# A change to a kernel

A Trainium2 kernel in raw Bass. Each change is traced through the code before it is run; then its result is given, and at the end why.

## The inputs

From the reference program:

~~~python
kernel_name = 'mk_metaformer_d1_conv_nhwc128_r4_95fa12'
_drawn_inputs = setup_inputs
def setup_inputs(seed: int=0):
    np.random.seed(seed)
    _w = jnp.asarray
    def _rec_inputs():
        import jax
        import jax.numpy as jnp
        _gk = jax.random.key(seed)
        x = -0.000125 + 0.9999 * jax.random.normal(jax.random.fold_in(_gk, 1), (16, 32, 32, 32), jnp.float32)
        return x
    x = _rec_inputs()
    def _L0_conv_setup():
        import jax, jax.numpy as jnp
        import numpy as np
        N, C, H, W = (16, 32, 32, 32)
        key = jax.random.key(seed)
        ks = jax.random.split(key, 11)
        u = lambda k, shape: jax.random.uniform(k, shape, jnp.float32, 0.1, 0.9)
        return {'x': jax.random.normal(ks[0], (N, C, H, W), jnp.float32), 'Wq': jax.random.normal(ks[1], (C, C), jnp.float32) / np.float32(np.sqrt(C)), 'Wk': jax.random.normal(ks[2], (C, C), jnp.float32) / np.float32(np.sqrt(C)), 'Wv': jax.random.normal(ks[3], (C, C), jnp.float32) / np.float32(np.sqrt(C)), 'rq': u(ks[4], (C, H, H)), 'rk': u(ks[5], (C, H, H)), 'rv': u(ks[6], (C, H, H)), 'Gq': u(ks[7], (1,)), 'Gk': u(ks[8], (1,)), 'Gv1': u(ks[9], (1,)), 'Gv2': u(ks[10], (1,))}
    _L0_conv_all = _L0_conv_setup()
    _L0_conv_in = {k: v for k, v in _L0_conv_all.items() if k in ('Wq', 'Wk', 'Wv', 'rq', 'rk', 'rv', 'Gq', 'Gk', 'Gv1', 'Gv2')}
    del _L0_conv_all
    def _L0_ffn_setup():
        import jax, jax.numpy as jnp
        import numpy as np
        BN_EPS = 1e-05
        key = jax.random.key(seed)
        k1, k2, k3 = jax.random.split(key, 3)
        B, T, I, H = (16, 512, 32, 32)
        x = jax.random.normal(k1, (B, T, I), dtype=jnp.float32)
        W = jax.random.normal(k2, (H, I), dtype=jnp.float32) * (1.0 / np.sqrt(I))
        V = jnp.linalg.qr(jax.random.normal(k3, (H, H), dtype=jnp.float32))[0]
        gamma = jnp.ones((H,), dtype=jnp.float32)
        beta = jnp.zeros((H,), dtype=jnp.float32)
        return {'x': x, 'W': W, 'V': V, 'gamma': gamma, 'beta': beta}
    _L0_ffn_all = _L0_ffn_setup()
    _L0_ffn_in = {k: v for k, v in _L0_ffn_all.items() if k in ('W', 'V', 'gamma', 'beta')}
    del _L0_ffn_all
    return {'x': x, 'L0_conv_Wq': _L0_conv_in['Wq'], 'L0_conv_Wk': _L0_conv_in['Wk'], 'L0_conv_Wv': _L0_conv_in['Wv'], 'L0_conv_rq': _L0_conv_in['rq'], 'L0_conv_rk': _L0_conv_in['rk'], 'L0_conv_rv': _L0_conv_in['rv'], 'L0_conv_Gq': _L0_conv_in['Gq'], 'L0_conv_Gk': _L0_conv_in['Gk'], 'L0_conv_Gv1': _L0_conv_in['Gv1'], 'L0_conv_Gv2': _L0_conv_in['Gv2'], 'L0_ffn_W': _L0_ffn_in['W'], 'L0_ffn_V': _L0_ffn_in['V'], 'L0_ffn_gamma': _L0_ffn_in['gamma'], 'L0_ffn_beta': _L0_ffn_in['beta']}
def setup_inputs(seed=0):
    import zlib
    import numpy as np
    out = dict(_drawn_inputs(seed))
    spreads = {'L0_ffn_gamma': (1.0, 0.6), 'L0_ffn_beta': (0.0, 0.456)}
    factors = {'L0_conv_rq': 3.801, 'L0_conv_rk': 6.431}
    for name, (base, spread) in spreads.items():
        noise = np.random.default_rng([zlib.crc32(name.encode()), seed]).standard_normal(out[name].shape)
        drawn = base * np.exp(spread * noise) if base else spread * noise
        out[name] = jnp.asarray(drawn.astype(out[name].dtype))
    for name, factor in factors.items():
        out[name] = (out[name] * factor).astype(out[name].dtype)
    return out
~~~

## The kernel

This version passes the check below. Parts that the changes do not touch are left out, as marked.

~~~python
from contextlib import ExitStack
import concourse.bass as bass
from concourse import mybir
P = 128
G = 4
Q = 4
C = 32
COLS = Q * C * C
IMG = C * C
BANK = 512
ROWS = 4
STREAMS = 4
SEG = C // STREAMS
GROUPS = SEG // ROWS
UNITS = 2 * Q
HALF = C // 2
PIECES4 = C // ROWS
CHUNKS = 4
RUN = 2
# ... lines 20 to 22 left out
LN_PARTS = [(0, 0, 16), (0, 16, 16), (1, 0, 32), (2, 0, 32), (3, 0, 32)]
ON_DVE = [(0, 3), (1, 1), (1, 3), (2, 1), (2, 3)]
PIECES = [(0, 4), (4, 2), (6, 2)]
# ... lines 26 to 36 left out
def metaformer_kernel(nc, x, Wq, Wk, Wv, rq, rk, rv, Gq, Gk, Gv1, Gv2, W, V, gamma, beta, out):
    d = float(C) ** 0.5
    x_dram = x.rearrange("(q g) c i j -> q (g c) (i j)", g=G)
    out_dram = out.rearrange("(q g) c i j -> (g c) q (i j)", g=G)
    with ExitStack() as ctx:
        def sb(name, shape, dt=F32):
            return ctx.enter_context(nc.sbuf_tensor(name, shape, dt))
        def sem(name):
            return ctx.enter_context(nc.semaphore(name))
        spread4 = sb("spread4", [P, Q, G, IMG])
        xin = sb("xin", [P, Q, C, C])
        y_tile = sb("y_tile", [P, COLS])
        u_tile = sb("u_tile", [P, COLS])
        v_tile = sb("v_tile", [P, COLS])
# ... lines 51 to 58 stand in the diff
        x2 = u_tile[:, :].rearrange("p (q i j) -> p q i j", q=Q, i=C)
        x2n = y_tile[:, :].rearrange("p (q i j) -> p q i j", q=Q, i=C)
        result = x2n
        v_t = v_tile[:, :].rearrange("p (j g c) -> p j g c", j=C, g=G)
        states = v_tile[:, :].rearrange("p (i q c) -> p i q c", i=C, q=Q)
        rel = rel_tile[:, :].rearrange("p (b g i j) -> p b g i j", b=2, g=G, i=HALF)
# ... lines 65 to 71 stand in the diff
        r_in = att_tile[0:2 * C, 0:IMG]
        rv_in = att_tile[:, IMG:2 * IMG]
        rv_s = att_tile[:, 2 * IMG:3 * IMG].rearrange("p (i h) -> p i h", i=C)
        back = xin[:, :, :, :].rearrange("p q i j -> p (q i j)")
        square = sb("square", [P, 2, IMG])
        stat = sb("stat", [P, 4, Q, C])
        soft = sb("soft", [P, 2, CHUNKS, C])
        stat2 = sb("stat2", [P, 4, UNITS, HALF])
        warm = sb("warm", [P, 2, STREAMS, Q, C + 1])
        wsmall = sb("wsmall", [P, 5, C])
        wturned = sb("wturned", [P, 3, C])
        m_fac = sb("m_fac", [P, C])
        w_bd = sb("w_bd", [P, 3, P])
        r_fac = sb("r_fac", [P, C, C])
        rv_t = sb("rv_t", [P, C, C])
# ... lines 87 to 92 left out
        blank = sb("blank", [P, BANK], BF16)
        bn = sb("bn", [P, UNITS, 6])
# ... lines 95 to 100 left out
        bn_eps = sb("bn_eps", [P, 1])
        table_load = sb("table_load", [P, 1])
        diff = square[:, :, :].rearrange("p b (k m) -> p (b k) m", k=2)
        agreed = sb("agreed", [P, 1])
        diffsum = sb("diffsum", [P, 1])
        repeat_flag = sb("repeat_flag", [1, 1], I32)
        ps = ctx.enter_context(nc.psum_tensor("ps", [P, 8, BANK], F32))
        names = """x_in0 x_in1 x_in2 x_in3 x_in4 wqk_in w_in r_in_s rv_in gates_in gates2_in affine_in zeros average_set
        spread_zero0 spread_zero1 spread_zero2 spread_zero3 y_in0 y_in1 y_in2 y_in3 att_in0 att_in1
        nought_set eps1_set eps2_set bn_eps_set ones_set blank_set turned wv_set w_spread
        m_product m_set w_set r_product r_ready rv_scaled rv_set
# ... lines 112 to 118 stand in the diff
        diff_d diff_sum agreed agree_count flag
        f_marked f_start f_seeded f_preact f_state f_turned""".split()
        S = {n: sem(n) for n in names}
        block = ctx.enter_context(nc.Block())
        def bank(k):
            return ps[:, k, :]
        def group(g):
            return slice(C * g, C * (g + 1))
        SCORE_A, SCORE_B = 2, 0
        SIDE = [6, 7]
        R_BANK = 0
        EARLY_BANKS = [0, 1, 6, 7]
        EARLY = len(EARLY_BANKS)
        WSUM_BANK = [0, 4]
        WX_BANK = [2, 3]
        def wait_y(eng, q):
            if q in (1, 2):
                eng.wait_ge(S["y_ready_pool"], q)
# ... lines 137 to 152 stand in the diff
            return t[:, HALF * (k // Q):HALF * (k // Q + 1), k % Q, :]
        def side_bank(n):
            return bank(SIDE[n % 2])
        def ln_scale(eng, n, done):
            q, row, k = LN_PARTS[n]
            eng.tensor_tensor(y[:, q, row:row + k, :], centred[:, q, row:row + k, :],
                              stat[:, 3, q, row:row + k].unsqueeze(2).broadcast_to([P, k, C]),
                              ALU.mult).then_inc(S[done], 1)
        def round_row(t):
            return (t - WARM) % SEG
# ... lines 163 to 185 left out
        for t in range(1, ROUNDS):
            if t == 1 or round_row(t) % ROWS == 0:
# ... lines 188 to 190 left out
        def rec_bank(t, r):
            return 2 * r + round_row(t) // ROWS
        def rec_slot(t, r):
            k = round_row(t) % ROWS
            return ps[:, rec_bank(t, r), P * k:P * (k + 1)]
        def seed_place(n, r):
            t, k = SEEDS[n]
            row, at = SEG * r + round_row(t), round_row(t) % ROWS
            return (bank(rec_bank(t, r))[:, P * at:P * (at + k)],
                    wx[:, row:row + k, :].rearrange("p i m -> p (i m)"))
# ... lines 201 to 203 left out
        def wait_seeded(eng, n, r):
            if (n, r) in ACT_SEEDED:
                eng.wait_ge(S["seeded_act"], ACT_SEEDED.index((n, r)) + 1)
            else:
                eng.wait_ge(S["seeded"], DVE_SEEDED.index((n, r)) + 1)
# ... lines 209 to 211 left out
        def wait_added(eng, n, r):
            for own in (True, False):
                before = [k for k, a in enumerate([a for a in ADDS if added_on_dve(*a) == own]) if a[1] == r and a[0] <= n]
                if before:
                    eng.wait_ge(S["added_dve"] if own else S["added_pool"], before[-1] + 1)
        @block.sync
        def _(sp):
            def load_x(n):
                q, row, k = LN_PARTS[n]
                sp.dma_start(xin[:, q, row:row + k, :].rearrange("p i j -> p (i j)"),
                             x_dram[q][:, C * row:C * (row + k)]).then_inc(S[f"x_in{n}"], 16)
            def load_small(k, w, done):
                sp.dma_start(wsmall[:, k, :], bass.AP(w.tensor, 0, [[0, G], [C, C], [1, C]])).then_inc(S[done], 16)
# ... lines 225 to 240 stand in the diff
            load_small(4, Wq, "wqk_in")
            load_x(2)
            load_x(3)
            load_x(4)
            for k, a in enumerate((rq, rk)):
                sp.dma_start(r_in[group(k), :], a.rearrange("c h i -> c (h i)")).then_inc(S["r_in_s"], 16)
            load_gate(0, Gq, "gates_in")
            load_gate(1, Gk, "gates_in")
            load_small(0, Wv, "w_in")
            load_small(1, W, "w_in")
# ... lines 251 to 253 left out
            for k, a in enumerate((gamma, beta)):
                sp.dma_start(affine[:, k:k + 1], bass.AP(a.tensor, 0, [[0, G], [1, C], [1, 1]])).then_inc(S["affine_in"], 16)
# ... lines 256 to 259 left out
            for g in range(G):
                sp.dma_start(rv_in[group(g), :], rv.rearrange("c h i -> c (h i)")).then_inc(S["rv_in"], 16)
            for n in range(CHUNKS):
                spread_att(n)
            for n, row, k in STORES:
                for r in order(WARM):
                    wait_added(sp, n, r)
                    rows = slice(SEG * r + row, SEG * r + row + k)
                    sp.dma_start(out_dram[:, :, C * rows.start:C * rows.stop],
                                 result[:, :, rows, :].rearrange("p q i j -> p q (i j)")).then_inc(S["stored"], 16)
            sp.wait_ge(S["flag"], 1)
            repeat = sp.value_load(repeat_flag[0:1, 0:1], min_val=0, max_val=1)
            with sp.If(repeat == 1):
                sp.wait_ge(S["f_turned"], 2 * STREAMS * GROUPS)
                sp.dma_start(out_dram, result[:, :, :, :].rearrange("p q i j -> p q (i j)")).then_inc(S["stored"], 16)
                sp.wait_ge(S["stored"], STORED + 16)
            sp.wait_ge(S["stored"], STORED)
        def turn_back(row, k, r):
            rows = slice(SEG * r + row, SEG * r + row + k)
            at = P * (SEG * r + row)
            return nc.vector.transpose(back[:, at:at + P * k].rearrange("p (q i j) -> p i q j", q=Q, i=k),
                                       states[:, rows, :, :])
        def add_back(eng, row, k, r):
            rows = slice(SEG * r + row, SEG * r + row + k)
            at = P * (SEG * r + row)
            return eng.tensor_tensor(result[:, :, rows, :], back[:, at:at + P * k].rearrange("p (q i j) -> p q i j", q=Q, i=k),
                                     x2[:, :, rows, :], ALU.add)
        @block.gpsimd
        def _(pool):
            nc.gpsimd.memset(nought[:, :], 0.0).then_inc(S["nought_set"], 1)
            nc.gpsimd.memset(ln1_eps[:, :], LN1_EPS).then_inc(S["eps1_set"], 1)
            nc.gpsimd.memset(spread4[:, 0, 2:4, :], 0.0).then_inc(S["spread_zero0"], 1)
            nc.gpsimd.memset(spread4[:, 2, :, :], 0.0).then_inc(S["spread_zero2"], 1)
            nc.gpsimd.memset(spread4[:, 3, 0:2, :], 0.0).then_inc(S["spread_zero3"], 1)
            def ln_centre(n):
                q = LN_PARTS[n][0]
                pool.wait_ge(S["ln_sum"], n + 1)
                nc.gpsimd.tensor_scalar(stat[:, 1, q, :], stat[:, 0, q, :], 1.0 / C, None, ALU.mult).then_inc(S["ln_mean"], 1)
                pool.wait_ge(S["ln_mean"], q)
                nc.gpsimd.tensor_tensor(centred[:, q, :, :], xin[:, q, :, :], stat[:, 1, q, :].unsqueeze(2).broadcast_to([P, C, C]),
                                        ALU.subtract).then_inc(S["ln_centred"], 1)
            ln_centre(2)
            nc.gpsimd.memset(spread4[:, 3, 2:4, :], 0.0).then_inc(S["spread_zero3"], 1)
# ... lines 303 to 312 left out
            for g in range(G):
                nc.gpsimd.tensor_copy(w_bd[group(g), :, group(g)], wturned[group(g), :, :]).then_inc(S["w_set"], 1)
# ... lines 315 to 321 left out
            pool.wait_ge(S["zeros"], 2)
            for k in range(1 - G, G):
                nc.gpsimd.affine_select(out=average[:, :, :], in_=average[:, :, :], compare_op=ALU.not_equal,
                                        fill=1.0 / G, base=C * k, pattern=[[-C, G], [-1, C]],
                                        channel_multiplier=1).then_inc(S["average_set"], 1)
                pool.wait_ge(S["average_set"], k + G)
            def shift_scores(n):
                pool.wait_ge(S["score_max"], n + 1)
                nc.gpsimd.tensor_tensor(att_m[:, n, :, :], att_m[:, n, :, :],
                                        soft[:, 0, n, :].unsqueeze(2).broadcast_to([P, C, C]),
# ... lines 332 to 343 stand in the diff
            def centre(k):
                pool.wait_ge(S["t_sum"], k + 1)
                nc.gpsimd.tensor_scalar(stat2[:, 1, k, :], stat2[:, 0, k, :], 1.0 / C, None, ALU.mult).then_inc(S["t_mean"], 1)
                pool.wait_ge(S["t_mean"], k + 1)
                nc.gpsimd.tensor_tensor(unit(x2n, k), unit(x2, k), stat2[:, 1, k, :].unsqueeze(2).broadcast_to([P, HALF, C]),
                                        ALU.subtract).then_inc(S["t_centred"], 1)
            def scale(k):
                pool.wait_ge(S["t_rstd"], k + 1)
                pool.wait_ge(S["t_squared"], k + 1)
                nc.gpsimd.tensor_tensor(unit(x2n, k), unit(x2n, k), stat2[:, 3, k, :].unsqueeze(2).broadcast_to([P, HALF, C]),
# ... lines 354 to 371 stand in the diff
                    add_back(nc.gpsimd, *PIECES[n], r).then_inc(S["added_pool"], 1)
        @block.scalar
        def _(act):
            act.wait_ge(S["nought_set"], 1)
            nc.scalar.copy(spread4[:, 1, :, :], nought[:, 0:1].unsqueeze(2).broadcast_to([P, G, IMG])
                           ).then_inc(S["spread_zero1"], 1)
            nc.scalar.preload_act_table(ACT.Sqrt)
            def ln_square(n):
                q, row, k = LN_PARTS[n]
                if n < 2:
# ... lines 382 to 388 left out
                nc.scalar.activation(square[:, n % 2, 0:C * k], centred[:, q, row:row + k, :].rearrange("p i j -> p (i j)"),
                                     ACT.Square).then_inc(S["ln_squared"], 1)
            def ln_std(n):
                q, row, k = LN_PARTS[n]
                act.wait_ge(S["ln_sum2"], n + 1)
                act.wait_ge(S["eps1_set"], 1)
                nc.scalar.activation(stat[:, 3, q, row:row + k], stat[:, 2, q, row:row + k], ACT.Sqrt,
                                     bias=ln1_eps[:, :], scale=1.0 / C).then_inc(S["ln_std"], 1)
            def spread_out(k, at):
                act.wait_ge(S["gates_in"], 32)
                act.wait_ge(S["wqk_in"], 32)
                nc.scalar.activation(spread[group(k), :].rearrange("p (g c) -> p g c", g=G),
                                     wsmall[group(k), at, :].unsqueeze(1).broadcast_to([C, G, C]), ACT.Identity,
                                     scale=gates[group(k), k:k + 1]).then_inc(S["w_spread"], 1)
            def u_half(q, k):
                act.wait_ge(S["u_product"], 2 * q + k + 1)
                nc.scalar.copy(u_tile[:, IMG * q + BANK * k:IMG * q + BANK * (k + 1)], bank(SIDE[k])).then_inc(S["u_half"], 1)
            def rel_out(n):
                rows = slice(ROWS * (n % 4), ROWS * (n % 4 + 1))
                act.wait_ge(S["rel_product"], n + 1)
                nc.scalar.copy(rel[:, n // 4, :, rows, :], side_bank(n).rearrange("p (i g j) -> p g i j", i=ROWS, g=G)
                               ).then_inc(S["rel_ready"], 1)
            def score_exp(n):
                act.wait_ge(S["score_shifted"], n + 1)
                nc.scalar.activation(att_tile[:, IMG * n:IMG * (n + 1)], att_tile[:, IMG * n:IMG * (n + 1)], ACT.Exp
                                     ).then_inc(S["score_exp"], 1)
            def value_out(n):
                act.wait_ge(S["value_product"], n - EARLY + 1)
                nc.scalar.copy(v_tile[:, BANK * n:BANK * (n + 1)], bank(n)).then_inc(S["value_ready"], 1)
            def turn_y(q):
                wait_y(act, q)
                if q == 2:
# ... lines 421 to 427 stand in the diff
            ln_square(1)
            ln_std(0)
            ln_std(1)
            ln_square(2)
            turn_y(0)
            ln_std(2)
            u_half(0, 0)
            u_half(0, 1)
            spread_out(0, 4)
            spread_out(1, 3)
# ... lines 438 to 448 left out
            nc.scalar.mul(r_fac[:, :, :], ps[:, R_BANK:R_BANK + 2, :].rearrange("p b (h i) -> p i (b h)", i=C), 1.0 / d
# ... lines 450 to 460 left out
            nc.scalar.activation(first_beta, ps[:, 3, 0:1], ACT.Identity, bias=affine[:, 1:2], scale=0.5).then_inc(S["first_beta"], 1)
            act.wait_ge(S["rv_in"], 16 * G)
            nc.scalar.mul(rv_s, rv_in.rearrange("p (h i) -> p i h", h=C), gates[:, 3:4]).then_inc(S["rv_scaled"], 1)
            nc.scalar.preload_act_table(ACT.Exp)
            for n in range(PIECES4):
                rel_out(n)
            score_exp(0)
            score_exp(1)
            value_out(4)
            value_out(5)
            value_out(6)
            value_out(7)
            score_exp(2)
# ... lines 474 to 483 stand in the diff
                                     unit(x2n, k), ACT.Square).then_inc(S["t_squared"], 1)
            def t_std(k):
                act.wait_ge(S["t_sum2"], k + 1)
                act.wait_ge(S["eps2_set"], 1)
                nc.scalar.activation(stat2[:, 3, k, :], stat2[:, 2, k, :], ACT.Sqrt,
# ... lines 489 to 515 stand in the diff
            wx_out(7)
            act.wait_ge(S["bn_var"], 1)
            act.wait_ge(S["bn_eps_set"], 1)
            nc.scalar.activation(std, ps[:, 7, 1:2], ACT.Sqrt, bias=bn_eps[:, :]).then_inc(S["bn_std"], 1)
            nc.scalar.activation(table_load[:, :], bn_eps[:, :], ACT.Sigmoid)
            act.wait_ge(S["bn_shift"], 1)
            def act_seeds(n):
                for m, r in ACT_SEEDED:
                    if m == n:
                        if rec_bank(SEEDS[n][0], r) == WARM_BANK:
                            act.wait_ge(S["warmed"], 1)
                        out, rows = seed_place(n, r)
                        nc.scalar.activation(out, rows, ACT.Identity, bias=shift, scale=scl
# ... lines 529 to 531 left out
            for t in range(ROUNDS):
                for r in order(t):
                    if t == 0:
                        nc.scalar.activation(state_out(t, r), wx_q[:, SEG * r + round_row(t), :, :],
                                             ACT.Sigmoid, bias=first_shift, scale=scl).then_inc(S["state"], 1)
# ... lines 537 to 553 left out
        def _(dve):
            nc.vector.memset(spread4[:, 0, 0:2, :], 0.0).then_inc(S["spread_zero0"], 1)
            def ln_sum(n):
                q, row, k = LN_PARTS[n]
                rows = slice(row, row + k)
                dve.wait_ge(S[f"x_in{n}"], 16)
                nc.vector.tensor_reduce(stat[:, 0, q, rows], xin[:, q, rows, :], AX_X, ALU.add).then_inc(S["ln_sum"], 1)
            def ln_centre(n):
                q, row, k = LN_PARTS[n]
                rows = slice(row, row + k)
                dve.wait_ge(S["ln_sum"], n + 1)
                nc.vector.scalar_tensor_tensor(out=centred[:, q, rows, :],
                                               in0=stat[:, 0, q, rows].unsqueeze(2).broadcast_to([P, k, C]), scalar=-1.0 / C,
                                               in1=xin[:, q, rows, :], op0=ALU.mult, op1=ALU.add).then_inc(S["ln_centred_dve"], 1)
            def ln_sum2(n):
                q, row, k = LN_PARTS[n]
                dve.wait_ge(S["ln_squared"], n + 1)
                nc.vector.tensor_reduce(stat[:, 2, q, row:row + k],
                                        square[:, n % 2, 0:C * k].rearrange("p (i j) -> p i j", j=C),
                                        AX_X, ALU.add).then_inc(S["ln_sum2"], 1)
            def ln_rstd(n):
                q, row, k = LN_PARTS[n]
                dve.wait_ge(S["ln_std"], n + 1)
                nc.vector.reciprocal(stat[:, 3, q, row:row + k], stat[:, 3, q, row:row + k]).then_inc(S["ln_rstd"], 1)
# ... lines 578 to 603 left out
            def early_out(n):
                dve.wait_ge(S["early_product"], n + 1)
                nc.vector.tensor_copy(v_tile[:, BANK * n:BANK * (n + 1)], bank(EARLY_BANKS[n])).then_inc(S["early_ready"], 1)
# ... lines 607 to 609 left out
            nc.vector.transpose(rv_t[:, :, :], rv_s).then_inc(S["rv_set"], 1)
            def score_add(n):
                first = SCORE_A if n < 2 else SCORE_B
                if n < 2:
                    dve.wait_ge(S["score_a"], 1)
                else:
                    dve.wait_ge(S["score_b_low"], 1)
                    dve.wait_ge(S["score_b_high"], 1)
                dve.wait_ge(S["rel_ready"], PIECES4 // 2 * (n // 2 + 1))
                gs = slice(2 * (n % 2), 2 * (n % 2) + 2)
                nc.vector.tensor_tensor(att[:, n, :, :, :],
                                        ps[:, first:first + 4, :].rearrange("p b (j g i) -> p g i (b j)", g=G, i=HALF)[:, gs],
                                        rel_x[:, n, :, :, :], ALU.add).then_inc(S["score_sum"], 1)
            def score_max(n):
                dve.wait_ge(S["score_sum"], n + 1)
                nc.vector.tensor_reduce(soft[:, 0, n, :], att_m[:, n, :, :], AX_X, ALU.max).then_inc(S["score_max"], 1)
            def weight_sum(n):
                dve.wait_ge(S["score_exp"], n + 1)
                nc.vector.tensor_reduce(soft[:, 1, n, :], att_m[:, n, :, :], AX_X, ALU.add).then_inc(S["weight_sum"], 1)
                dve.wait_ge(S["weight_sum"], n + 1)
                nc.vector.reciprocal(soft[:, 1, n, :], soft[:, 1, n, :]).then_inc(S["weight_recip"], 1)
            def relv_out(n):
                rows = slice(ROWS * n, ROWS * (n + 1))
                dve.wait_ge(S["relv_product"], n + 1)
                nc.vector.tensor_tensor(x2[:, :, rows, :], bank(4 + n % 4).rearrange("p (i q j) -> p q i j", i=ROWS, q=Q),
# ... lines 635 to 648 stand in the diff
            score_max(3)
            weight_sum(2)
            weight_sum(3)
            weigh(3)
            for n in range(PIECES4 // 2):
                relv_out(n)
            def residual(k):
                half, q = k // Q, k % Q
                dve.wait_ge(S["relv_ready"], 4 * (half + 1))
                dve.wait_ge(S["wsum_product"], half + 1)
                first = WSUM_BANK[half]
# ... lines 660 to 672 stand in the diff
                                        AX_X, ALU.add).then_inc(S["t_sum2"], 1)
# ... lines 674 to 735 stand in the diff
            gmean, gvar, off, spr, negmean = (bnv[:, k:k + 1] for k in range(5))
            dve.wait_ge(S["bn_part"], UNITS)
            nc.vector.bn_aggr(bnv[:, 0:2], bn[:, :, :]).then_inc(S["bn_group"], 1)
            dve.wait_ge(S["bn_mean"], 1)
            nc.vector.tensor_tensor(off, gmean, ps[:, 7, 0:1], ALU.subtract).then_inc(S["bn_off"], 1)
            nc.vector.tensor_scalar(negmean, ps[:, 7, 0:1], -1.0, None, ALU.mult).then_inc(S["bn_mean_s"], 1)
            dve.wait_ge(S["bn_off"], 1)
            nc.vector.scalar_tensor_tensor(out=spr, in0=off, scalar=off, in1=gvar, op0=ALU.mult,
                                           op1=ALU.add).then_inc(S["bn_spread"], 1)
            dve.wait_ge(S["bn_std"], 1)
# ... lines 746 to 748 left out
            nc.vector.tensor_tensor(scl, std, affine[:, 0:1], ALU.mult).then_inc(S["bn_scale"], 1)
# ... lines 750 to 752 left out
            nc.vector.scalar_tensor_tensor(out=first_shift, in0=scl, scalar=negmean, in1=first_beta, op0=ALU.mult,
                                           op1=ALU.add).then_inc(S["first_shift"], 1)
            nc.vector.scalar_tensor_tensor(out=shift, in0=scl, scalar=negmean, in1=affine[:, 1:2], op0=ALU.mult,
                                           op1=ALU.add).then_inc(S["bn_shift"], 1)
            dve.wait_ge(S["bn_shift"], 1)
            def seed(n, r):
                out, rows = seed_place(n, r)
                return nc.vector.tensor_scalar(out, rows, scl, shift, ALU.mult, ALU.add)
# ... lines 761 to 767 left out
            def finish(n):
                row, k = PIECES[n]
                for r in order(WARM):
                    dve.wait_ge(S["state"], count(WARM + row + k - 1, r))
                    turn_back(row, k, r).then_inc(S["turned_back"], 1)
                for r in order(WARM):
                    if added_on_dve(n, r):
                        dve.wait_ge(S["turned_back"], ADDS.index((n, r)) + 1)
                        add_back(nc.vector, row, k, r).then_inc(S["added_dve"], 1)
# ... lines 777 to 785 left out
            nc.vector.tensor_tensor_reduce(diff[:, 1, :], diff[:, 0, :], diff[:, 0, :], 1.0, 0.0,
                                           ALU.mult, ALU.add, diffsum[:, :]).then_inc(S["diff_sum"], 1)
# ... lines 788 to 794 left out
            with dve.If(repeat == 1):
# ... lines 796 to 804 left out
                for h in range(GROUPS):
                    for r in range(STREAMS):
                        n = GROUPS * (STREAMS * h + r)
                        turn_back(ROWS * h, ROWS, r).then_inc(S["f_turned"], 1)
                        dve.wait_ge(S["f_turned"], n + 1)
                        add_back(nc.vector, ROWS * h, ROWS, r).then_inc(S["f_turned"], 1)
                        dve.wait_ge(S["f_turned"], n + 2)
        @block.tensor
        def _(pe):
            pe.wait_ge(S["wqk_in"], 32)
            for g in range(G):
                ins = nc.tensor.matmul(ps[group(g), 1, 0:C], wsmall[group(g), 3, :], wsmall[group(g), 4, :],
                                       start=True, stop=True)
            ins.then_inc(S["m_product"], 1)
            def keep_warm(k, n):
                for _ in range(n):
                    ins = nc.tensor.matmul(bank(k), xin[:, 0, 0:4, :].rearrange("p i j -> p (i j)"),
# ... lines 822 to 824 left out
            def relative_factor():
                pe.wait_ge(S["w_spread"], 2)
                pe.wait_ge(S["r_in_s"], 16 * 2)
                for k in range(2):
                    ins = nc.tensor.matmul(bank(R_BANK + k), spread[:, :], r_in[:, BANK * k:BANK * (k + 1)],
                                           start=True, stop=True)
                ins.then_inc(S["r_product"], 1)
            def project_u(q):
                wait_y(pe, q)
                for k in range(2):
                    if q >= 1:
                        pe.wait_ge(S["u_half"], 2 * (q - 1) + k + 1)
                    for g in range(G):
                        p = group(g)
                        ins = nc.tensor.matmul(bank(SIDE[k])[p, :], m_fac[p, :],
                                               y_tile[p, IMG * q + BANK * k:IMG * q + BANK * (k + 1)],
                                               start=True, stop=True)
                    ins.then_inc(S["u_product"], 1)
            def score(half, j, q):
# ... lines 844 to 850 stand in the diff
                    for q in range(Q):
                        ins = score(half, j, q)
                return ins
            def relative_scores(n):
                if n >= 2:
                    pe.wait_ge(S["rel_ready"], n - 1)
# ... lines 857 to 863 stand in the diff
                for k in range(ROWS):
                    j = ROWS * n + k
                    for q in range(Q):
                        ins = nc.tensor.matmul(bank(at)[group(q), P * k:P * (k + 1)], y[:, q, :, j],
                                               w_bd[:, 0, :], start=True, stop=True)
                ins.then_inc(S[done], 1)
            def relative_values(n):
                half, row = n // 4, ROWS * (n % 4)
                if n < 4:
                    pe.wait_ge(S["value_ready"], n + 1)
                else:
                    pe.wait_ge(S["relv_ready"], n - 3)
# ... lines 876 to 882 stand in the diff
                first = WSUM_BANK[half]
                for j in range(C):
                    if half and j % 8 == 0:
                        pe.wait_ge(S["relv_ready"], 5 + j // 8)
# ... lines 887 to 893 stand in the diff
                pe.wait_ge(S["t_turned"], k + 1)
                if k < 2:
                    pe.wait_ge(S["x2_ready"], Q)
                else:
                    pe.wait_ge(S["wx_ready"], k - 1)
                nc.tensor.matmul(bank(WX_BANK[k % 2]), w_bd[:, 1, :], by_row(tokens, k),
                                 start=True, stop=True).then_inc(S["wx_product"], 1)
            pe.wait_ge(S["x_in0"], 16)
            keep_warm(2, 4)
            pe.wait_ge(S["m_set"], 1)
# ... lines 904 to 922 left out
            scores(0, range(C)).then_inc(S["score_a"], 1)
            pe.wait_ge(S["early_ready"], EARLY)
            for n in range(PIECES4):
                relative_scores(n)
            scores(1, range(HALF)).then_inc(S["score_b_low"], 1)
            pe.wait_ge(S["score_sum"], 2)
            scores(1, range(HALF, C)).then_inc(S["score_b_high"], 1)
            pe.wait_ge(S["rel_ready"], PIECES4)
            for n in range(EARLY, PIECES4):
# ... lines 932 to 934 left out
            for n in range(PIECES4 // 2):
                relative_values(n)
            pe.wait_ge(S["score_sum"], CHUNKS)
            weighted_sums(0)
            pe.wait_ge(S["att_in1"], 16 * Q * 2)
            for n in range(PIECES4 // 2, PIECES4):
                relative_values(n)
            weighted_sums(1)
            def blank_banks(ks):
                for k in ks:
                    ins = nc.tensor.matmul(bank(k), blank[:, 0:P], blank[:, :], start=True, stop=True)
                return ins
            pe.wait_ge(S["blank_set"], 1)
            pe.wait_ge(S["x2_ready"], Q)
# ... lines 949 to 952 left out
            pe.wait_ge(S["x2_ready"], UNITS)
# ... lines 954 to 980 left out
            with pe.If(repeat == 1):
                nc.tensor.matmul(bank(0), w_bd[:, 2, :], wx[:, 0:ROWS, :].rearrange("p i m -> p (i m)"),
                                 start=True, stop=True).then_inc(S["f_marked"], 1)
                with pe.Fori(0, SEGMENTS - 1) as n:
                    pe.wait_ge(S["f_start"], n + 1)
                    for s in range(SEG):
                        for r in range(STREAMS):
                            if s % ROWS == 0:
                                pe.wait_ge(S["f_seeded"], n * (GROUPS * STREAMS) + (STREAMS * (s // ROWS) + r + 1))
# ... lines 990 to 1015 left out
~~~

## The check

Each version is built for the chip and then run in the instruction-level simulator with its race detector on. The run must end, and the outputs must be finite and agree with the reference within bounds. A version can fail by a data race, a semaphore race, a deadlock, NaN or inf, wrong values, a read of memory that it has not written, or a refusal by the build. The simulator fills memory that was never written with NaN and refuses most reads of bytes that still belong to an earlier tile.

## Change 1, to the kernel above

~~~diff
--- before.py
+++ after.py
@@ -51,8 +51,8 @@
         rel_tile = sb("rel_tile", [P, COLS])
         att_tile = sb("att_tile", [P, COLS])
         y = y_tile[:, :].rearrange("p (q i j) -> p q i j", q=Q, i=C)
-        y_bd = spread4[:, :, :, :].rearrange("p q g (jp i t) -> p q g jp i t", i=C, t=RUN)
-        att_bd = spread4[:, :, :, :].rearrange("p x q (jp g i t) -> p x q jp g i t", g=2, i=HALF, t=RUN)
+        y_bd = spread4[:, :, :, :].rearrange("p q g (b jp i t) -> p q g b jp i t", b=2, i=HALF, t=RUN)
+        att_bd = spread4[:, :, :, :].rearrange("p g q (b jp i t) -> p g q b jp i t", b=2, i=HALF, t=RUN)
         centred = rel_tile[:, :].rearrange("p (q i j) -> p q i j", q=Q, i=C)
         u = u_tile[:, :].rearrange("p (q h j) -> p q h j", q=Q, h=C)
         turned_y = [att_tile[:, 3 * IMG:4 * IMG], u_tile[:, 3 * IMG:4 * IMG], att_tile[:, 0:IMG], att_tile[:, 3 * IMG:4 * IMG]]
@@ -65,7 +65,7 @@
         rel_x = rel_tile[:, :].rearrange("p (x g i j) -> p x g i j", x=CHUNKS, g=2, i=HALF)
         tokens = rel_tile[:, :].rearrange("p (i q c) -> p i q c", i=C, q=Q)
         att = att_tile[:, :].rearrange("p (x g i j) -> p x g i j", x=CHUNKS, g=2, i=HALF)
-        turned_att = rel_tile[:, :].rearrange("p (x jp m t) -> p x m jp t", x=CHUNKS, m=C, t=RUN)
+        turned_att = rel_tile[:, :].rearrange("p (x g jp i t) -> p x g i jp t", x=CHUNKS, g=2, i=HALF, t=RUN)
         att_m = att_tile[:, :].rearrange("p (x m j) -> p x m j", x=CHUNKS, j=C)
         wx = att_tile[:, :].rearrange("p (i m) -> p i m", i=C)
         wx_q = att_tile[:, :].rearrange("p (i q c) -> p i q c", i=C, q=Q)
@@ -112,7 +112,7 @@
         ln_sum ln_mean ln_centred_dve ln_centred ln_squared ln_sum2 ln_std ln_rstd y_ready_dve y_ready_pool y_turned_act
         u_product u_half rel_product rel_ready score_a score_b_low score_b_high score_sum score_max score_shifted
         score_exp weight_sum weight_recip weights weights_dve wsum_product early_product early_ready value_product value_ready
-        relv_product relv_ready t_centred_dve x2_ready t_sum t_mean t_centred t_squared t_sum2 t_std t_rstd t_norm t_norm_dve
+        relv_product relv_ready x2_ready t_sum t_mean t_centred t_squared t_sum2 t_std t_rstd t_norm
         t_turned wx_product wx_ready bn_part bn_group  bn_mean bn_mean_s bn_off bn_spread
         bn_var bn_std bn_rstd bn_scale bn_shift half_product first_beta first_shift seeded_act
         warm_zero warmed seeded preact state turned_back added_dve added_pool stored
@@ -137,16 +137,13 @@
             else:
                 eng.wait_ge(S["y_ready_dve"], {0: 2, 3: 3}[q])
         def in_pairs(t):
-            return t.rearrange("p (jp i t) -> p i jp t", i=C, t=RUN)
+            return t.rearrange("p (b jp i t) -> p b i jp t", b=2, i=HALF, t=RUN)
         def by_pairs(t):
             return t.rearrange("p i (jp t) -> p i jp t", t=RUN)
         def recip_of(n):
-            return soft[:, 1, n, :].unsqueeze(2).unsqueeze(3).broadcast_to([P, C, C // RUN, RUN])
+            return soft[:, 1, n // 2, HALF * (n % 2):HALF * (n % 2 + 1)].unsqueeze(2).unsqueeze(3).broadcast_to([P, HALF, C // RUN, RUN])
         def wait_weights(eng, n):
-            if n < CHUNKS - 1:
-                eng.wait_ge(S["weights"], n + 1)
-            else:
-                eng.wait_ge(S["weights_dve"], 1)
+            eng.wait_ge(S["weights_dve" if n % 2 else "weights"], 2 * (n // 2 + 1))
         def unit(t, k):
             return t[:, k % Q, HALF * (k // Q):HALF * (k // Q + 1), :]
         def by_row(t, k):
@@ -225,16 +222,19 @@
             def load_gate(k, gate, done):
                 sp.dma_start(gates[:, k:k + 1], bass.AP(gate.tensor, 0, [[0, P], [1, 1]])).then_inc(S[done], 16)
             def spread_y(q):
-                sp.wait_ge(S["y_turned_act"], q + 1)
+                sp.wait_ge(S["y_turned_act"], 2 * (q + 1))
                 sp.wait_ge(S[f"spread_zero{q}"], 2 if q in (0, 3) else 1)
                 for g in range(G):
                     sp.dma_start(spread4[group(g), q, g, :], turned_y[q][group(g), :]).then_inc(S[f"y_in{q}"], 16)
             def spread_att(n):
                 wait_weights(sp, n)
-                sp.wait_ge(S["score_b_high"], 1)
+                half, gs = n // 2, slice(2 * (n % 2), 2 * (n % 2) + 2)
+                sp.wait_ge(S["score_b_high" if half else "score_a"], 1)
+                sp.wait_ge(S["rel_product"], PIECES4 // 2 * (half + 1))
                 for q in range(Q):
-                    sp.dma_start(spread4[group(q), n, q, :], rel_tile[group(q), IMG * n:IMG * (n + 1)]
-                                 ).then_inc(S[f"att_in{n // 2}"], 16)
+                    sp.dma_start(spread4[group(q), gs, q, BANK * half:BANK * (half + 1)],
+                                 rel_tile[group(q), IMG * n:IMG * (n + 1)].rearrange("p (g k) -> p g k", g=2)
+                                 ).then_inc(S[f"att_in{half}"], 16)
             load_x(0)
             load_x(1)
             load_small(3, Wk, "wqk_in")
@@ -332,12 +332,12 @@
                                         ALU.subtract).then_inc(S["score_shifted"], 1)
             def weigh(n):
                 pool.wait_ge(S["weight_recip"], n + 1)
-                nc.gpsimd.tensor_tensor(turned_att[:, n, :, :, :], by_pairs(att_m[:, n, :, :]), recip_of(n), ALU.mult
-                                        ).then_inc(S["weights"], 1)
+                for g in range(2):
+                    nc.gpsimd.tensor_tensor(turned_att[:, n, g, :, :, :], by_pairs(att[:, n, g, :, :]), recip_of(2 * n + g), ALU.mult
+                                            ).then_inc(S["weights"], 1)
             shift_scores(0)
             shift_scores(1)
             weigh(0)
-            weigh(1)
             shift_scores(2)
             shift_scores(3)
             weigh(2)
@@ -354,18 +354,20 @@
                                         ALU.mult).then_inc(S["t_norm"], 1)
             centre(0)
             centre(1)
+            scale(0)
             centre(2)
             centre(3)
-            scale(0)
             scale(1)
+            centre(4)
             scale(2)
-            scale(3)
-            centre(4)
             centre(5)
             centre(6)
+            scale(3)
+            centre(7)
             scale(4)
             scale(5)
             scale(6)
+            scale(7)
             for n, r in ADDS:
                 if not added_on_dve(n, r):
                     pool.wait_ge(S["turned_back"], ADDS.index((n, r)) + 1)
@@ -421,7 +423,8 @@
                     act.wait_ge(S["r_product"], 1)
                 if q == 3:
                     act.wait_ge(S["y_in0"], 16 * G)
-                nc.scalar.copy(in_pairs(turned_y[q]), by_pairs(y[:, q, :, :])).then_inc(S["y_turned_act"], 1)
+                for b in range(2):
+                    nc.scalar.copy(in_pairs(turned_y[q])[:, b], by_pairs(y[:, q, HALF * b:HALF * (b + 1), :])).then_inc(S["y_turned_act"], 1)
             ln_square(0)
             act.wait_ge(S["m_product"], 1)
             nc.scalar.mul(m_fac[:, :], ps[:, 1, 0:C], 1.0 / d).then_inc(S["m_set"], 1)
@@ -474,10 +477,7 @@
             score_exp(3)
             nc.scalar.preload_act_table(ACT.Sqrt)
             def t_square(k):
-                if k < UNITS - 1:
-                    act.wait_ge(S["t_centred"], k + 1)
-                else:
-                    act.wait_ge(S["t_centred_dve"], 1)
+                act.wait_ge(S["t_centred"], k + 1)
                 if k >= 2:
                     act.wait_ge(S["t_sum2"], k - 1)
                 nc.scalar.activation(square[:, k % 2, 0:BANK].rearrange("p (i j) -> p i j", j=C),
@@ -489,27 +489,29 @@
                                      bias=ln2_eps[:, :], scale=1.0 / C).then_inc(S["t_std"], 1)
             def wx_out(k):
                 act.wait_ge(S["wx_product"], k + 1)
+                if k >= UNITS - 2:
+                    act.wait_ge(S["bn_part"], k + 1)
                 nc.scalar.copy(by_row(wx_q, k), bank(WX_BANK[k % 2]).rearrange("p (i c) -> p i c", c=C)).then_inc(S["wx_ready"], 1)
             t_square(0)
+            t_std(0)
             t_square(1)
-            t_std(0)
+            t_std(1)
             t_square(2)
-            t_std(1)
+            t_std(2)
+            wx_out(0)
             t_square(3)
-            t_std(2)
             t_std(3)
             t_square(4)
-            wx_out(0)
+            t_std(4)
             t_square(5)
-            wx_out(1)
             t_square(6)
-            wx_out(2)
+            t_std(5)
             t_square(7)
-            t_std(4)
-            t_std(5)
-            wx_out(3)
             t_std(6)
             t_std(7)
+            wx_out(1)
+            wx_out(2)
+            wx_out(3)
             wx_out(4)
             wx_out(5)
             wx_out(6)
@@ -635,14 +637,16 @@
                                         xin[:, :, rows, :], ALU.add).then_inc(S["relv_ready"], 1)
             def weigh(n):
                 dve.wait_ge(S["weight_recip"], n + 1)
-                nc.vector.tensor_tensor(turned_att[:, n, :, :, :], by_pairs(att_m[:, n, :, :]), recip_of(n), ALU.mult
-                                        ).then_inc(S["weights_dve"], 1)
+                for g in range(2):
+                    nc.vector.tensor_tensor(turned_att[:, n, g, :, :, :], by_pairs(att[:, n, g, :, :]), recip_of(2 * n + g), ALU.mult
+                                            ).then_inc(S["weights_dve"], 1)
             score_add(0)
             score_max(0)
             score_add(1)
             score_max(1)
             weight_sum(0)
             weight_sum(1)
+            weigh(1)
             score_add(2)
             score_max(2)
             score_add(3)
@@ -660,13 +664,9 @@
                 nc.vector.tensor_tensor(unit(x2, k),
                                         ps[:, first:first + 4, :].rearrange("p b (j q i) -> p q i (b j)", q=Q, i=HALF)[:, q],
                                         unit(x2, k), ALU.add).then_inc(S["x2_ready"], 1)
+            def t_sum(k):
                 dve.wait_ge(S["x2_ready"], k + 1)
                 nc.vector.tensor_reduce(stat2[:, 0, k, :], unit(x2, k), AX_X, ALU.add).then_inc(S["t_sum"], 1)
-                if k == UNITS - 1:
-                    dve.wait_ge(S["t_sum"], k + 1)
-                    nc.vector.scalar_tensor_tensor(out=unit(x2n, k), in0=stat2[:, 0, k, :].unsqueeze(2).broadcast_to([P, HALF, C]),
-                                                   scalar=-1.0 / C, in1=unit(x2, k), op0=ALU.mult, op1=ALU.add
-                                                   ).then_inc(S["t_centred_dve"], 1)
             def t_sum2(k):
                 dve.wait_ge(S["t_squared"], k + 1)
                 nc.vector.tensor_reduce(stat2[:, 2, k, :], square[:, k % 2, 0:BANK].rearrange("p (m j) -> p m j", j=C),
@@ -674,62 +674,65 @@
             def t_rstd(k):
                 dve.wait_ge(S["t_std"], k + 1)
                 nc.vector.reciprocal(stat2[:, 3, k, :], stat2[:, 3, k, :]).then_inc(S["t_rstd"], 1)
-                if k == UNITS - 1:
-                    dve.wait_ge(S["t_rstd"], k + 1)
-                    dve.wait_ge(S["t_squared"], k + 1)
-                    nc.vector.tensor_tensor(unit(x2n, k), unit(x2n, k),
-                                            stat2[:, 3, k, :].unsqueeze(2).broadcast_to([P, HALF, C]),
-                                            ALU.mult).then_inc(S["t_norm_dve"], 1)
             def t_turn(k):
-                if k < UNITS - 1:
-                    dve.wait_ge(S["t_norm"], k + 1)
-                else:
-                    dve.wait_ge(S["t_norm_dve"], 1)
+                dve.wait_ge(S["t_norm"], k + 1)
                 nc.vector.transpose(by_row(tokens, k), unit(x2n, k)).then_inc(S["t_turned"], 1)
             def bn_part(k):
-                dve.wait_ge(S["wx_ready"], k + 1)
-                nc.vector.bn_stats(bn[:, k, :], by_row(wx_q, k)).then_inc(S["bn_part"], 1)
+                if k < UNITS - 2:
+                    dve.wait_ge(S["wx_ready"], k + 1)
+                    nc.vector.bn_stats(bn[:, k, :], by_row(wx_q, k)).then_inc(S["bn_part"], 1)
+                else:
+                    dve.wait_ge(S["wx_product"], k + 1)
+                    nc.vector.bn_stats(bn[:, k, :], bank(WX_BANK[k % 2])).then_inc(S["bn_part"], 1)
             residual(0)
+            t_sum(0)
             relv_out(4)
+            residual(1)
             relv_out(5)
-            residual(1)
+            t_sum(1)
+            t_sum2(0)
+            residual(2)
+            t_rstd(0)
+            t_sum(2)
+            t_sum2(1)
+            t_turn(0)
+            residual(3)
             relv_out(6)
+            t_sum2(2)
             relv_out(7)
-            residual(2)
-            residual(3)
-            t_sum2(0)
-            t_sum2(1)
-            t_rstd(0)
-            t_sum2(2)
+            t_sum(3)
+            residual(4)
             t_rstd(1)
+            t_sum(4)
+            t_rstd(2)
+            residual(5)
             t_sum2(3)
-            t_rstd(2)
+            t_sum(5)
+            residual(6)
+            t_sum2(4)
+            t_sum(6)
             t_rstd(3)
-            residual(4)
-            t_turn(0)
-            residual(5)
-            t_turn(1)
-            residual(6)
-            t_turn(2)
             residual(7)
-            t_turn(3)
-            t_sum2(4)
             t_sum2(5)
-            t_rstd(4)
+            t_sum(7)
             bn_part(0)
             t_sum2(6)
+            t_rstd(4)
+            t_turn(1)
+            t_sum2(7)
+            t_turn(2)
             t_rstd(5)
+            t_turn(3)
             bn_part(1)
-            t_sum2(7)
+            t_turn(4)
+            bn_part(2)
             t_rstd(6)
-            t_turn(4)
+            t_turn(5)
             t_rstd(7)
-            bn_part(2)
-            t_turn(5)
+            bn_part(3)
             t_turn(6)
+            bn_part(4)
             t_turn(7)
-            bn_part(3)
-            bn_part(4)
             bn_part(5)
             bn_part(6)
             bn_part(7)
@@ -844,7 +847,7 @@
                 first = SCORE_B if half else SCORE_A
                 at = G * HALF * (j % 8)
                 return nc.tensor.matmul(ps[group(q), first + j // 8, at:at + G * HALF].rearrange("p (g i) -> p g i", g=G),
-                                        u[:, q, :, j], y_bd[:, q, :, j // RUN, HALF * half:HALF * (half + 1), j % RUN],
+                                        u[:, q, :, j], y_bd[:, q, :, half, j // RUN, :, j % RUN],
                                         start=True, stop=True)
             def scores(half, js):
                 for j in js:
@@ -857,7 +860,7 @@
                 for k in range(ROWS):
                     for q in range(Q):
                         ins = nc.tensor.matmul(side_bank(n)[group(q), P * k:P * (k + 1)].rearrange("p (g jp t) -> p g jp t", g=G, t=RUN),
-                                               r_fac[:, ROWS * n + k, :], y_bd[:, q, :, :, ROWS * n + k, :],
+                                               r_fac[:, ROWS * n + k, :], y_bd[:, q, :, n // 4, :, ROWS * (n % 4) + k, :],
                                                start=True, stop=True)
                 ins.then_inc(S["rel_product"], 1)
             def project_values(n, at, done):
@@ -876,7 +879,7 @@
                 for k in range(ROWS):
                     for g in range(G):
                         ins = nc.tensor.matmul(bank(4 + n % 4)[group(g), P * k:P * (k + 1)].rearrange("p (q jp t) -> p q jp t", q=Q, t=RUN),
-                                               rv_t[:, ROWS * n + k, :], att_bd[:, 2 * half + g // 2, :, :, g % 2, row + k, :],
+                                               rv_t[:, ROWS * n + k, :], att_bd[:, g, :, half, :, row + k, :],
                                                start=True, stop=True)
                 ins.then_inc(S["relv_product"], 1)
             def weighted_sums(half):
@@ -887,7 +890,7 @@
                     at = Q * HALF * (j % 8)
                     for g in range(G):
                         ins = nc.tensor.matmul(ps[group(g), first + j // 8, at:at + Q * HALF].rearrange("p (q i) -> p q i", q=Q),
-                                               v_t[:, j, g, :], att_bd[:, 2 * half + g // 2, :, j // RUN, g % 2, :, j % RUN],
+                                               v_t[:, j, g, :], att_bd[:, g, :, half, j // RUN, :, j % RUN],
                                                start=True, stop=True)
                 ins.then_inc(S["wsum_product"], 1)
             def project_wx(k):
~~~

### Trace

**Step 1. Hunks in order.**
- Views: `y_bd`, `att_bd` (both over `spread4`) and `turned_att` (over `rel_tile`) gain a row-half axis. `att_bd` becomes `p g q (b jp i t)`.
- Names: `t_centred_dve` and `t_norm_dve` are removed.
- Helpers: `in_pairs`, `recip_of` and `wait_weights` change.
- SP: `spread_y` waits for twice the count. `spread_att` writes two half slots and waits by half.
- Pool: `weigh` issues two instructions, `weigh(1)` leaves, and `centre(7)` and `scale(7)` arrive in a new order.
- ACT: `turn_y` issues two copies, `t_square` waits on `t_centred` for every unit, `wx_out` waits on `bn_part` for k of 6 and 7, and the order is new.
- DVE: `weigh(1)` arrives, `t_sum` is split from `residual`, unit 7's centre and scale leave, `bn_part(6)` and `bn_part(7)` read PSUM, and the order is new.
- PE: operand indices of four matmul loops change.

**Step 2. The y layout.** `in_pairs` splits 1024 columns as b=2, jp=16, i=16, t=2. `in_pairs(turned_y[q])[:, b]` is [P,16,16,2], and `by_pairs(y[:, q, HALF*b:...])` is [P,16,16,2] as (i, jp, t). Row i and column j therefore land at b=i//16, jp=j//2, t=j%2. `score` reads `y_bd[:, q, :, half, j // RUN, :, j % RUN]`, which is (g, i) with steps 1024 and 2, 64 columns, matching its output. `relative_scores(5)`, k=2, is row 22: b=1, index 4+2=6, and 16+6=22. The shape (4,16,2) is 128. `spread_y` waits 2, 4, 6, 8 against two increments per q. The layout agrees.

**Step 3. The weights layout and counts.** For n=3, g=1, `recip_of(7)` is `soft[:, 1, 3, 16:32]`, and `att[:, 3, 1]` holds the same rows 16..31 of that chunk. The output `turned_att[:, 3, 1]` occupies 512 columns at 3584, (jp, i, t). Pool's `weights` is 2 after `weigh(0)` and 4 after `weigh(2)`. DVE's `weights_dve` is 2 after `weigh(1)` and 4 after `weigh(3)`. `wait_weights` asks 2, 2, 4, 4 for n=0..3, each on one engine's counter. These values close the count.

**Step 4. Are the off-diagonal zeros still right for `att_bd`?** y wrote `spread4[group(g), q, g, :]`, so partition group a fills slots [*, a]. The weights write `spread4[group(q), gs, q, ...]`, again slots [*, a] for group a. The DMA shapes are [32,2,512] on both sides. n=0,1 fill columns 0..511 of all four slots and n=2,3 fill 512..1023. The increments to `att_in0` are 2·4·16=128, as `16 * Q * 2` expects. `relative_values` reads (q, jp, t) at row `row + k`, and `weighted_sums` reads (q, i) at j. Both match their outputs.

**Step 5. Does the earlier store of half 0 overwrite y still being read?** Readers of b=0 are `scores(0, ...)` and `relative_scores(0..3)`. The SP waits `score_a` and `rel_product` at 4. Matmuls complete in program order, as the Trainium skill's TensorE page states, so one increment on the last one covers the group. `scores(1, ...)` may still run, but it reads columns 512 and up. For half 1 the waits are `score_b_high` and `rel_product` at 8. Those two waits close it.

**Step 6. Does `weigh(1)` on DVE meet other users of `rel_tile`?** It writes columns 1024..2047. Their reader `score_add(1)` precedes `score_max`, `shift_scores`, `score_exp` and `weight_sum(1)`, and `weight_recip` at 2 is waited on. `rel_out(4..7)` writes columns from 2048. For a deadlock: `score_exp(1)` needs `rel_out(0..7)`, which needs only PE work before `scores(1, ...)`. None appears.

**Step 7. Does `t_turn(0)`, now early, overwrite chunks still being sent?** `by_row(tokens, 0)` covers columns 0..2047, read by the half 0 DMAs. It follows `residual(0)`, hence `wsum_product`, and `weighted_sums(0)` precedes the wait on `att_in1`. The PE's wait on `att_in0` would be in lines 932 to 934, which are left out. Units 4..7 touch columns from 2048 and follow `wsum_product` at 2, after the printed `att_in1` wait.

**Step 8. The tail, run for deadlock.**
- First trips: `t_sum2(0)` needs `t_square(0)`, then centre(0). `t_rstd(0)` needs `t_std(0)`. `t_turn(0)` needs `scale(0)`, which Pool places after centre(1), and `t_sum(1)` is earlier on DVE.
- All of `relv_out(4..7)` precede `residual(4)`. `t_sum2(2)` before `relv_out(7)` needs `t_square(2)`, which is before `wx_out(0)` on ACT.
- `wx_out(0)` needs `project_wx(0)`. If that stood after `pe.wait_ge(S["x2_ready"], UNITS)`, then `residual(7)`, behind `t_sum2(3)`, behind `t_square(3)`, behind `wx_out(0)`, would close a cycle. `project_wx(0)` is in lines 949 to 952 or 954 to 980, left out. The function's own `x2_ready` wait for k<2 is only at Q, which fits a call before UNITS. No printed line decides it.
- Given the early call, the middle runs. Pool's centre(4) needs `t_sum(4)`, after `t_rstd(1)`. scale(2) needs `t_rstd(2)`, after `t_sum(4)`. centre(6) needs `t_sum(6)`, behind `t_sum2(4)`, whose square needs only centre(4).
- The last part: centre(7) needs `t_sum(7)`, behind `t_sum2(5)`. `t_square(7)` needs `t_sum2` at 6. `wx_out(1)` needs `t_std(7)`, hence `t_sum2(7)`, ahead of `bn_part(1)` on DVE. `bn_part(5)` needs `t_turned` at 6, already issued.

**Step 9. `bn_part(6)` and `bn_part(7)` from PSUM.** Banks 2 and 3 hold 512 values in (i, c) order, the order of `by_row(wx_q, k)`. VectorE may read PSUM. `wx_out(6)` waits `bn_part` at 7, so ACT and DVE do not share bank 2. `wx_out(7)` waits 8. `project_wx(7)` waits `wx_ready` at 6, so bank 3 is free. No cycle: `bn_part(6)` waits `wx_product`, not `wx_ready`.

**Step 10. What did the dropped `wx_ready` waits at 7 and 8 also order?** DVE's `seed` reads `wx`, and ACT reads `wx_q` at t=0. DVE now last waits `wx_ready` at 6. Before seeding it waits `bn_std`, issued on ACT after `wx_out(7)`. The skill's PSUM page calls the ScalarE queue strict FIFO, and `bn_std` fires on completion, so `wx_out(7)` precedes it. ACT itself waits `bn_shift`, which follows `bn_std`. This is thinner than before, resting on that in-order completion.

**Step 11. Unit 7 on Pool.** centre(7) waits `t_sum` at 8 and its own `t_mean` at 8. scale(7) waits `t_rstd` and `t_squared` at 8. `t_turn(7)` waits `t_norm` at 8. All operands are SBUF. `t_square(7)` waits `t_centred` at 8, so the removed names have no printed user left.

**Step 12. Weighing.** No printed line gives a fault. The possible ones are the cycle of step 8, should the left-out PE order put `project_wx(0)` late, and a race over `wx` units 6 and 7. The riskiest new access is the half 0 store over `spread4`, closed by `sp.wait_ge(S["score_b_high" if half else "score_a"], 1)` with the `rel_product` wait. The forecast is a pass.

Verdict before the run: it passes the check (chance of passing: 73 in 100).

### Result

The version passed the check.

## Why change 1 passed

A near version failed with a data race:

~~~text
PsumBankConflict: PSUM bank conflict (core 0): Activation READ(ps) and the earlier DVE READ(ps) both use PSUM bank 2, partitions 0-31, and nothing orders them: the earlier instruction is DVE instruction #103 and engine Activation is only synchronized with DVE instructions through #99.
Prior Instruction I-998 : DVE BNStats wait:S[wx_product]>=7 out=[dt.float32@bn_set+36:[[48, 128], [1, 6]]] in=[dt.float32@ps_set+1024:[[4096, 128], [1, 512]]]  update:S[bn_part]++1
Current Instruction I-486 : ACT TensorCopy wait:S[wx_product]>=7 out=[dt.float32@att_tile_set+2112:[[4096, 128], [128, 16], [1, 32]]] in=[dt.float32@ps_set+1024:[[4096, 128], [1, 512]]]  update:S[wx_ready]++1
~~~

From that version to this one:

~~~diff
--- before.py
+++ after.py
@@ -490,4 +490,6 @@
             def wx_out(k):
                 act.wait_ge(S["wx_product"], k + 1)
+                if k >= UNITS - 2:
+                    act.wait_ge(S["bn_part"], k + 1)
                 nc.scalar.copy(by_row(wx_q, k), bank(WX_BANK[k % 2]).rearrange("p (i c) -> p i c", c=C)).then_inc(S["wx_ready"], 1)
             t_square(0)
~~~

The version holds because the new pairing of ACT and DVE on a PSUM bank is ordered. For units 6 and 7, `bn_part` now reads `bank(WX_BANK[k % 2])` directly, while `wx_out` on ACT copies out the same bank. Apart from the guard, both wait only for `wx_product` at k + 1. `if k >= UNITS - 2:` with `act.wait_ge(S["bn_part"], k + 1)` makes ACT start after the DVE read completes.

The near version lacked exactly those two lines. Its message pairs I-998, a `BNStats` writing `bn_set+36` (6 × 6, so unit 6), with I-486, a copy writing `att_tile_set+2112` (16 × 128 + 2 × 32, again unit 6). Both read 512 values from `ps_set+1024`, bank 2, and both carry `wait:S[wx_product]>=7`. Two reads of one bank count as a conflict by the message. The Trainium skill's PSUM page says the same: reads against reads raise `PSUM_COLLISION`. Unit 7 in bank 3 had the same shape; not run separately.

The guard adds no cycle, since `bn_part(6)` and `bn_part(7)` wait on `wx_product`, not on `wx_ready`. The units below 6 need no guard: their `bn_part` reads SBUF after `wx_ready`.

On a chip. No chip run of this version is shown, and a pass in the simulator leaves that open.

The trace in hindsight. The forecast was right. Step 9 decided it: it saw ACT and DVE meeting on banks 2 and 3 and closed both with `bn_part` at 7 and 8. Step 12 nonetheless named the half 0 store as the riskiest access, not this pair.

Step 8 is false in "whose square needs only centre(4)": `t_square(4)` also waits `t_sum2` at 3, and ACT issues it after `t_std(3)`, which needs `t_sum2` at 4. DVE issues `t_sum2(3)` before `t_sum2(4)`, so the conclusion stands.

Step 1 is false for `turned_att`: the axis it gains is `g`, the chunk's two slots of `gs`, while the row half lies in the chunk index, as `half = n // 2` in `spread_att` shows. Steps 3 and 4 use the axis correctly.

Steps 7 and 8 rested on left-out PE lines and said so. The pass settles step 8's possible cycle: `project_wx(0)` is not called too late. It also shows that the simulator found no race over `wx` units 6 and 7 or over the early `t_turn(0)`.

To carry over. When a change lets a second engine read a PSUM bank that another engine also copies out, check that one of the two reads waits for the other's completion; sharing a wait on the producing matmul orders neither.
